# A change to a kernel

A Trainium2 kernel in raw Bass. Each change is traced through the code before it is run; then its result is given, and at the end why.

## The inputs

From the reference program:

~~~python
kernel_name = 'mk_xattn_ffn_d1_seqx_r8_ed7b4d'
~~~

The reference program's inputs, by name, type and shape:

~~~text
x: float32 [2, 512, 128]
ctx_1024: float32 [2, 32, 128]
L0_xattn_Wq: float32 [128, 128]
L0_xattn_bq: float32 [128]
L0_xattn_Wk: float32 [128, 128]
L0_xattn_bk: float32 [128]
L0_xattn_Wv: float32 [128, 128]
L0_xattn_bv: float32 [128]
L0_xattn_Wo: float32 [128, 128]
L0_xattn_bo: float32 [128]
L0_ffn_gate_weight: float32 [32, 128]
L0_ffn_e_score_correction_bias: float32 [32]
L0_ffn_experts_gate_up: float32 [32, 128, 128]
L0_ffn_experts_down: float32 [32, 128, 64]
L0_ffn_shared_gate_w: float32 [128, 128]
L0_ffn_shared_up_w: float32 [128, 128]
L0_ffn_shared_down_w: float32 [128, 128]
~~~

## The kernel

This version passes the check below. Parts that the changes do not touch are left out, as marked.

~~~python
from contextlib import ExitStack
import concourse.bass as bass
from concourse import mybir
F32 = mybir.dt.float32
F32R = mybir.dt.float32r
BF16 = mybir.dt.bfloat16
ALU = mybir.AluOpType
ACT = mybir.ActivationFunctionType
AXIS_X = mybir.AxisListType.X
P = 128
B = 2
SEQ = 512
TPB = SEQ // P
T = B * SEQ
HEADS, HD, KEYS = 16, 8, 32
HPG = P // KEYS
HG = HEADS // HPG
EXPERTS, GROUPS, TOP_GROUPS, TOP_K = 32, 8, 4, 6
# ... lines 19 to 21 left out
PAIRS = EXPERTS // 2
W_GU, W_D = 2 * P, P
W_PAIR = W_GU + W_D
# ... lines 25 to 27 left out
STEADY = 11
NEAR = (8, 4)
# ... lines 30 to 36 stand in the diff
    first, last = PAIRS + 1, PAIRS + NEAR[1] + 1
    if first <= n <= last:
        return tuple(m for m in (n - 1, n) if m >= first and (m < n or n == last))
# ... lines 40 to 43 left out
W_CUTS = [0, 3, 6, 11, PAIRS + 1]
EPS = 1e-5
# ... lines 46 to 49 left out
def columns(names):
    at, where = 0, {}
    for name, n in names:
        where[name] = (at, at + n)
# ... lines 54 to 56 left out
SMALL_CUTS = [0, SMALL_AT["wv"][0], SMALL_W]
def xattn_moe(nc, x_tok, small_in, weights_in, route_rows, out_t):
    ctx = ExitStack()
    with ctx:
        def sb(name, shape, dt=F32):
            return ctx.enter_context(nc.sbuf_tensor(name, shape, dt))
        def sem(name):
            return ctx.enter_context(nc.semaphore(name))
        routes = sb("routes", [P, SLOTS * SEQ])
        x, xn, xb, inverse, y = (routes[:, n * T:(n + 1) * T] for n in range(5))
        probs = routes[:, 5 * T:(5 + HG) * T].rearrange("p (b g s) -> p b g s", b=B, g=HG)
        small = sb("small", [P, SMALL_W])
        raw_w = sb("raw_w", [P, (PAIRS + 1) * W_PAIR])
        def part(name):
            return small[:, SMALL_AT[name][0]:SMALL_AT[name][1]]
        eps_col = sb("eps_col", [P, 1])
        act_scratch = sb("act_scratch", [P, 1])
        warm = sb("warm", [P, SEQ], BF16)
        ident = sb("ident", [P, P])
# ... lines 76 to 83 left out
        kblk_hi = sb("kblk_hi", [P, B, HEADS, KEYS], F32R)
        kblk_lo = sb("kblk_lo", [P, B, HEADS, KEYS], F32R)
        v_rep = sb("v_rep", [P, B, P])
# ... lines 87 to 93 stand in the diff
        xn_lo = sb("xn_lo", [P, T], F32R)
        q_hi = sb("q_hi", [P, T], F32R)
        q_lo = sb("q_lo", [P, T], F32R)
        smax = sb("smax", [P, B * TPB, P])
        smax_t = sb("smax_t", [P, T], F32R)
        v_own = sb("v_own", [P, B, HG, ROWS])
        att_t = sb("att_t", [P, T])
        stats2 = sb("stats2", [P, B * TPB, 6])
        mv2 = sb("mv2", [P, TPB, 2])
        rstd2 = sb("rstd2", [P, B * TPB])
        minus_half = sb("minus_half", [P, TPB])
        var_eps = sb("var_eps", [P, B * TPB])
        yn = sb("yn", [P, T])
        yn_hi = sb("yn_hi", [P, T], F32R)
        yn_lo = sb("yn_lo", [P, T], F32R)
        gate_hi = sb("gate_hi", [P, EXPERTS], F32R)
        gate_lo = sb("gate_lo", [P, EXPERTS], F32R)
# ... lines 111 to 123 left out
        comb_t = sb("comb_t", [P, SEQ], F32R)
        comb_rows = sb("comb_rows", [EXPERTS, T])
        w_hi = [sb(f"w_hi{p}", [P, W_PAIR], F32R) for p in range(PAIRS + 1)]
        w_lo = [sb(f"w_lo{p}", [P, W_PAIR], F32R) for p in range(PAIRS + 1)]
        nmr = sb("nmr", [P, B * TPB])
        nmr2 = sb("nmr2", [P, B * TPB])
        act_g = [sb(f"act_g{j}", [P, SEQ]) for j in range(2)]
        h = [sb(f"h{j}", [P, SEQ]) for j in range(H_BUFS)]
# ... lines 132 to 141 stand in the diff
            return raw_w[:, ring_at(n):ring_at(n) + SEQ]
# ... lines 143 to 153 stand in the diff
        router_bank = [bank[7], bank[7]]
        acc = [bank[0], bank[1]]
# ... lines 156 to 161 stand in the diff
        small_in_s = [sem(f"small_in{n}") for n in range(2)]
        w_in = [sem(f"w_in{n}") for n in range(len(W_CUTS) - 1)]
        rows_out = per_batch("rows_out")
# ... lines 165 to 175 left out
        xb_ready = per_batch("xb_ready")
# ... lines 177 to 180 left out
        rstd2_ready = per_batch("rstd2_ready")
# ... lines 182 to 185 left out
        std_ready = per_batch("std_ready")
        k_hi_ready = sem("k_hi_ready")
        xn_act_ready = per_batch("xn_act_ready")
        xn_hi_ready = per_batch("xn_hi_ready")
        q_hi_ready = per_batch("q_hi_ready")
# ... lines 191 to 197 stand in the diff
        comb_hi_ready = sem("comb_hi_ready")
        comb_rows_ready = per_batch("comb_rows_ready")
# ... lines 200 to 203 left out
        vec_step = sem("vec_step")
        var_ready = per_batch("var_ready")
        nmr_ready = per_batch("nmr_ready")
# ... lines 207 to 212 stand in the diff
        att_ready = per_batch("att_ready")
        y_ready = per_batch("y_ready")
        var2_ready = per_batch("var2_ready")
        nmr2_ready = per_batch("nmr2_ready")
        yn_lo_ready = per_batch("yn_lo_ready")
        comb_ready = per_batch("comb_ready")
        comb_lo_ready = sem("comb_lo_ready")
        gu_ready = sem("gu_ready")
        h_ready = sem("h_ready")
        last_gu_ready = sem("last_gu_ready")
        kv_done = sem("kv_done")
        xn_t_done = per_batch("xn_t_done")
        q_done = per_batch("q_done")
# ... lines 226 to 229 left out
        proj_done = per_batch("proj_done")
# ... lines 231 to 251 left out
        def tile_of(tensor, b, t, w=P):
            i = b * TPB + t
            return tensor[:, i * w:(i + 1) * w]
        def row(tensor, b):
            return tensor[:, b * SEQ:(b + 1) * SEQ]
        def stretch(tensor, b, lo, hi):
            return tensor[:, b * SEQ + lo * P:b * SEQ + hi * P]
        def slot(s):
            return routes[:, s * SEQ:(s + 1) * SEQ]
        SLOTS_OF = [list(range(10, 10 + FAR[0])), [1, 3, 5, 7, 9, 6, 8, 0, 2, 4] + list(range(10, FAR[1]))]
        def keys_of(keys, b):
            return keys[:, b * KEYS:(b + 1) * KEYS].bitcast(F32).unsqueeze(1).broadcast_to([P, HEADS, KEYS])
        def moments_of(b):
# ... lines 265 to 270 stand in the diff
            return router_bank[b][:, 0:TPB * GROUPS].rearrange("p (t g) -> p t g", t=TPB)
        def chosen_scale(b):
# ... lines 273 to 279 left out
        def _(sp):
            for n in range(2):
                sp.dma_start(row(x, n), x_tok[:, n * SEQ:(n + 1) * SEQ]).then_inc(x_in[n], 16)
                lo, hi = SMALL_CUTS[n:n + 2]
                sp.dma_start(small[:, lo:hi], small_in[:, lo:hi]).then_inc(small_in_s[n], 16)
            for n, (lo, hi) in enumerate(zip(W_CUTS, W_CUTS[1:])):
                sp.dma_start(raw_w[:, lo * W_PAIR:hi * W_PAIR],
                             weights_in[:, lo * W_PAIR:hi * W_PAIR]).then_inc(w_in[n], 16)
            def rows(b):
                sp.wait_ge(comb_rows_ready[b], 1)
                sp.dma_start(row(route_rows, b), row(comb_rows, b)).then_inc(rows_out[b], 16)
# ... lines 291 to 312 left out
        def _(pool):
            steps = [0]
            def step(ins):
                steps[0] += 1
                ins.then_inc(pool_step, 1)
                pool.wait_ge(pool_step, steps[0])
            nc.gpsimd.memset(eps_col[:], EPS).then_inc(eps_set, 1)
# ... lines 320 to 334 left out
            nc.gpsimd.affine_select(out=neg_pick_r[:].rearrange("p g (h k) -> p g h k", h=HPG),
                                    in_=neg_pick[:].rearrange("p g (h k) -> p g h k", h=HPG),
                                    compare_op=ALU.is_equal, fill=0.0, base=0,
                                    pattern=[[-ROWS, HG], [-1, HPG], [0, KEYS]],
                                    channel_multiplier=1).then_inc(neg_pick_set, 1)
            step(nc.gpsimd.memset(minus_half[:], -0.5))
            nc.gpsimd.memset(smax[:], 0.0).then_inc(smax_set, 1)
            def keys_high(b):
                nc.gpsimd.tensor_tensor(kblk_hi[:, b], keys_of(k_hi, b), head_mask(),
                                        ALU.mult).then_inc(kblk_hi_ready[b], 1)
            def keys_low(b):
                pool.wait_ge(kv_read, 1)
                nc.gpsimd.tensor_tensor(kblk_lo[:, b], keys_of(k_lo, b), head_mask(),
                                        ALU.mult).then_inc(kblk_lo_ready[b], 1)
            def values(b):
                pool.wait_ge(kv_read, 2)
                mask = local_head[:].rearrange("p h d -> p (h d)").unsqueeze(1).broadcast_to([P, HG, HPG * HD])
                nc.gpsimd.tensor_tensor(v_own[:, b], v_rep[:, b].rearrange("p (g c) -> p g c", g=HG), mask,
                                        ALU.mult).then_inc(v_own_ready[b], 1)
            def with_bias(b):
                pool.wait_ge(small_in_s[1], 16)
                pool.wait_ge(x_in[b], 16)
                nc.gpsimd.tensor_tensor(row(xb, b).rearrange("p (t f) -> p t f", t=TPB),
                                        row(x, b).rearrange("p (t f) -> p t f", t=TPB),
# ... lines 359 to 365 stand in the diff
                v = slice(b * TPB + lo, b * TPB + hi)
                pool.wait_ge(var2_ready[b], count)
                nc.gpsimd.tensor_tensor(rstd2[:, v], var_eps[:, v], minus_half[:, lo:hi],
                                        ALU.pow).then_inc(rstd2_ready[b], 1)
            def gated(n):
                pool.wait_ge(silu_ready, n + 1)
                pool.wait_ge(up_read, n)
                nc.gpsimd.tensor_tensor(gu(n), gu(n), act_g[n % 2][:], ALU.mult).then_inc(gu_pool_ready, 1)
            def low_part(n):
                pool.wait_ge(h_hi_ready, n + 1)
                nc.gpsimd.tensor_tensor(h_lo[n % 2], product_of(n), h_hi[n % 2].bitcast(F32),
                                        ALU.subtract).then_inc(h_lo_ready, 1)
# ... lines 378 to 380 left out
            keys_high(0)
# ... lines 382 to 397 stand in the diff
            step(nc.gpsimd.affine_select(out=pick, in_=pick, compare_op=ALU.not_equal, fill=1.0, base=0,
                                         pattern=[[-2, NEAR[0]], [-1, 2], [0, INTER]], channel_multiplier=1))
# ... lines 400 to 406 stand in the diff
            low_weights(13)
            gated(2)
            low_weights(14)
# ... lines 410 to 420 left out
        def _(act):
            tables = [0]
            def load_table(func):
                if tables[0]:
                    act.wait_ge(table, tables[0])
                tables[0] += 1
                nc.scalar.activation(act_scratch[:], eps_col[:], func).then_inc(table, 1)
# ... lines 428 to 434 stand in the diff
                    i = b * TPB + t
                    nc.scalar.activation(tile_of(xn, b, t), tile_of(x, b, t), ACT.Identity, bias=nmr[:, i:i + 1],
                                         scale=rstd[:, i:i + 1]).then_inc(xn_act_ready[b], 1)
            def normalise_again(b, tiles, count):
                act.wait_ge(nmr2_ready[b], count)
                for t in tiles:
                    i = b * TPB + t
                    nc.scalar.activation(tile_of(yn, b, t), tile_of(y, b, t), ACT.Identity, bias=nmr2[:, i:i + 1],
                                         scale=rstd2[:, i:i + 1]).then_inc(yn_ready[b], 1)
            def evacuate(dst, src, wait, n, ready):
                act.wait_ge(wait, n)
                nc.scalar.activation(dst, src, ACT.Copy).then_inc(ready, 1)
            def query(b):
                act.wait_ge(q_done[b], 1)
                nc.scalar.activation(row(q_hi, b), q_bank[b][:], ACT.Identity,
                                     bias=part("bq")).then_inc(q_hi_ready[b], 1)
            def exps(b, g):
                act.wait_ge(score_t_done[b], g + 1)
                nc.scalar.activation(probs[:, b, g], shift_bank[b][g][:], ACT.Exp,
                                     scale=HD ** -0.5).then_inc(probs_ready[b], 1)
            def sigmoid(b):
                act.wait_ge(logits_done[b], 1)
                nc.scalar.activation(row(score_t, b), router_bank[b][0:EXPERTS, :],
# ... lines 458 to 464 stand in the diff
                                         ACT.Copy).then_inc(w_hi_ready, 1)
# ... lines 466 to 470 left out
            def up_out(n):
                act.wait_ge(up_done, n + 1)
                act.wait_ge(w_lo_ready, split_under(n))
                nc.scalar.activation(gu(n), up_bank[n % 2][:], ACT.Copy).then_inc(up_read, 1)
            def high_part(n):
# ... lines 476 to 481 left out
                nc.scalar.activation(h_hi[n % 2], product_of(n), ACT.Copy).then_inc(h_hi_ready, 1)
# ... lines 483 to 493 left out
            deviation(0)
            act.wait_ge(kv_done, 1)
# ... lines 496 to 501 stand in the diff
            load_table(ACT.Exp)
# ... lines 503 to 537 stand in the diff
            silu(6)
# ... lines 539 to 543 left out
            silu(8)
            high_part(4)
            high_weights(16)
            high_part(5)
            normalise_again(1, range(TPB), 1)
            silu(9)
            high_part(6)
            evacuate(row(yn_hi, 1), yn_bank[1][0][:], yn_t_done[1], 1, yn_hi_ready[1])
            high_part(7)
# ... lines 553 to 558 left out
            for n in range(STEADY, UNITS):
# ... lines 560 to 567 left out
                if n == PAIRS + LAG + 1:
                    act.wait_ge(down_done, PAIRS + 1)
                    nc.scalar.activation(row(result, 0), acc[0][:], ACT.Copy).then_inc(result_ready[0], 1)
            act.wait_ge(down_done, UNITS + 1)
            for half in range(2):
                nc.scalar.activation(stretch(result, 1, 2 * half, 2 * half + 2),
                                     acc[1][:, 2 * half * P:2 * (half + 1) * P],
                                     ACT.Copy).then_inc(result_ready[1 + half], 1)
            act.wait_ge(result_ready[2], 1)
            act.dma_start(stretch(out_t, 1, 2, 4), stretch(result, 1, 2, 4)).then_inc(out_done, 16)
        @block.vector
        def _(dve):
            steps = [0]
            def mark(ins):
                steps[0] += 1
                ins.then_inc(vec_step, 1)
            def settle():
                dve.wait_ge(vec_step, steps[0])
            def step(ins):
                mark(ins)
                settle()
            def moments(src, st, out, b, lo=0, hi=TPB):
                for t in range(lo, hi):
                    mark(nc.vector.bn_stats(st[:, b * TPB + t], tile_of(src, b, t)))
                settle()
                for t in range(lo, hi):
                    last = nc.vector.bn_aggr(out[:, t], st[:, b * TPB + t])
                return last
            def reciprocal_deviation(b):
# ... lines 597 to 628 stand in the diff
                cols = slice(b * SEQ + 2 * half * P, b * SEQ + 2 * (half + 1) * P)
                dve.wait_ge(av_done[b][half], 1)
                step(nc.vector.reciprocal(inverse[:, cols], where[:, 2 * P:4 * P]))
                nc.vector.tensor_tensor(att_t[:, cols], where[:, 0:2 * P], inverse[:, cols],
                                        ALU.mult).then_inc(att_ready[b], 1)
            def residual(b, lo, hi, count):
                dve.wait_ge(proj_done[b], count)
                dve.wait_ge(xb_ready[b], 1)
                nc.vector.tensor_tensor(stretch(y, b, lo, hi), proj_bank[b][lo // 2][:, lo * P:hi * P],
                                        stretch(xb, b, lo, hi), ALU.add).then_inc(y_ready[b], 1)
                dve.wait_ge(y_ready[b], count)
                mark(moments(y, stats2, moments_of(b), b, lo, hi))
                settle()
                v = slice(b * TPB + lo, b * TPB + hi)
                nc.vector.tensor_scalar(var_eps[:, v], moments_of(b)[:, lo:hi, 1], EPS, 0.0, ALU.add,
                                        ALU.add).then_inc(var2_ready[b], 1)
            def shift_again(b, lo, hi, count):
                v = slice(b * TPB + lo, b * TPB + hi)
                dve.wait_ge(rstd2_ready[b], count)
                nc.vector.scalar_tensor_tensor(nmr2[:, v], moments_of(b)[:, lo:hi, 0], -1.0, rstd2[:, v], ALU.mult,
                                               ALU.mult).then_inc(nmr2_ready[b], 1)
            def normalise_again(b, tiles, count):
                dve.wait_ge(rstd2_ready[b], count)
                for t in tiles:
                    i = b * TPB + t
                    nc.vector.tensor_scalar(tile_of(yn, b, t), tile_of(y, b, t), mv2[:, t, 0:1], rstd2[:, i:i + 1],
                                            ALU.subtract, ALU.mult).then_inc(yn_ready[b], 1)
            def route_groups(b):
                dve.wait_ge(score_back[b], 1)
                step(nc.vector.tensor_tensor(sfc[:, b], router_scores(b),
                                             part("ebias").unsqueeze(1).broadcast_to([P, TPB, EXPERTS]), ALU.add))
# ... lines 660 to 696 left out
            def route_low(b):
                dve.wait_ge(comb_hi_ready, b + 1)
                nc.vector.tensor_tensor(comb_t[EXPERTS:2 * EXPERTS, :], router_bank[b][0:EXPERTS, :],
                                        comb_t[0:EXPERTS, :].bitcast(F32), ALU.subtract).then_inc(comb_lo_ready, 1)
            def gated(n):
                dve.wait_ge(silu_ready, n + 1)
                dve.wait_ge(up_done, n + 1)
                out = gu(n) if n == 0 or spread_out(n) else up_bank[n % 2][:]
                if n < RING:
                    dve.wait_ge(w_lo_ready, split_under(n))
                elif spread_out(n):
                    dve.wait_ge(h_ready, n - RING)
                nc.vector.tensor_tensor(out, up_bank[n % 2][:], act_g[n % 2][:], ALU.mult).then_inc(gu_ready, 1)
            def weighted(n):
# ... lines 711 to 720 left out
                    route = slot(SLOTS_OF[b][i])
# ... lines 722 to 728 stand in the diff
            step(nc.vector.tensor_copy(wq_hi[:], part("wq")))
            dve.wait_ge(k_hi_ready, 1)
            nc.vector.scalar_tensor_tensor(k_lo[:], k_ps[:, 0:B * KEYS], part("bk"), k_hi[:].bitcast(F32),
                                           ALU.add, ALU.subtract).then_inc(kv_read, 1)
# ... lines 733 to 757 stand in the diff
            normalise_again(0, (0, 1), 1)
            shift_again(0, 2, 4, 2)
            low_of(stretch(yn_lo, 0, 0, 2), stretch(yn_hi, 0, 0, 2), yn_bank[0][0][:, 0:2 * P], yn_hi_ready[0], 1,
# ... lines 761 to 774 stand in the diff
            gated(5)
            weighted(2)
            gated(6)
            weighted(3)
            residual(1, 0, 4, 1)
            weighted(4)
            gated(7)
            weighted(5)
            gated(8)
            weighted(6)
            shift_again(1, 0, 4, 1)
            weighted(7)
            gated(9)
            weighted(8)
            low_of(row(yn_lo, 1), row(yn_hi, 1), yn_bank[1][0][:], yn_hi_ready[1], 1, yn_lo_ready[1])
# ... lines 790 to 810 left out
            for half in range(2):
                cols = slice(half * 2 * P, (half + 1) * 2 * P)
                nc.vector.tensor_tensor(h[n % H_BUFS][:, cols], up_bank[n % 2][:, cols], act_g[n % 2][:, cols],
                                        ALU.mult).then_inc(last_gu_ready, 1)
        @block.tensor
        def _(pe):
# ... lines 817 to 821 left out
            def turn(where, src, b, lo, hi):
                for t in range(lo, hi):
                    last = nc.tensor.transpose(where[:, t * P:(t + 1) * P], tile_of(src, b, t), ident[:])
                return last
            def query_high(b):
# ... lines 827 to 833 stand in the diff
                low(q_bank[b][:], (wq_hi[:], wq_lo[:]), (row(xn_hi, b), row(xn_lo, b))).then_inc(q_done[b], 1)
            def scores(b, t):
                if t == 0:
                    pe.wait_ge(q_hi_ready[b], 1)
                    pe.wait_ge(kblk_hi_ready[b], 1)
                    if b == 0:
                        pe.wait_ge(kv_read, 1)
# ... lines 841 to 852 stand in the diff
                    last.then_inc(smax_t_done[b], 1)
# ... lines 854 to 857 left out
            def query_for(tensor, b, g):
                return tensor[rows_of(g), b * SEQ:(b + 1) * SEQ]
# ... lines 860 to 866 stand in the diff
                    pe.wait_ge(smax_ready[1], 3)
                for g in range(HG):
# ... lines 869 to 873 left out
            def shifted_low(b):
                pe.wait_ge(q_lo_ready[b], 1)
# ... lines 876 to 878 left out
            def shift(b):
                pe.wait_ge(neg_pick_set, 1)
                pe.wait_ge(smax_t_ready[b], 1)
                for g in range(HG):
                    nc.tensor.matmul(shift_bank[b][g][:], neg_pick_r[rows_of(g), g], query_for(smax_t, b, g),
                                     start=False, stop=True).then_inc(score_t_done[b], 1)
            def head_sums(b, half):
                pe.wait_ge(v_own_ready[b], 1)
                pe.wait_ge(probs_ready[b], HG)
                if half == 0:
                    pe.wait_ge(*((xn_lo_ready[1], 1) if b == 0 else (smax_t_ready[b], 1)))
                tokens = slice(2 * half * P, 2 * (half + 1) * P)
                for g in range(HG):
                    rows = slice(g * ROWS, (g + 1) * ROWS)
                    nc.tensor.matmul(sum_bank[b][half][rows, 0:2 * P], v_own[:, b, g], probs[:, b, g, tokens],
                                     start=True, stop=True)
                for g in range(HG):
                    rows = slice(g * ROWS, (g + 1) * ROWS)
                    last = nc.tensor.matmul(sum_bank[b][half][rows, 2 * P:4 * P],
                                            local_head[:].rearrange("p h d -> p (h d)"), probs[:, b, g, tokens],
                                            start=True, stop=True)
                last.then_inc(av_done[b][half], 1)
            def project(b, lo, hi, count):
                pe.wait_ge(att_ready[b], count)
                for t in range(lo, hi):
                    last = nc.tensor.matmul(proj_bank[b][lo // 2][:, t * P:(t + 1) * P], tile_of(att_t, b, t), part("wo"),
                                            start=True, stop=True)
                last.then_inc(proj_done[b], 1)
            def turn_yn(b, lo, hi):
# ... lines 908 to 917 stand in the diff
                out, lhs_t, rhs = router_bank[b][0:EXPERTS, :], (gate_hi[:], gate_lo[:]), (row(yn_hi, b), row(yn_lo, b))
# ... lines 919 to 921 left out
            def turn_scores(b):
                pe.wait_ge(sigmoid_ready[b], 1)
                for t in range(TPB):
                    last = nc.tensor.transpose(router_scores(b)[:, t], tile_of(score_t, b, t), ident[0:EXPERTS, 0:EXPERTS])
                last.then_inc(score_back[b], 1)
            def turn_rows(b):
                pe.wait_ge(comb_ready[b], 1)
                for t in range(TPB):
                    last = nc.tensor.transpose(router_bank[b][0:EXPERTS, t * P:(t + 1) * P], comb[:, b, t], ident[:])
                last.then_inc(comb_rows_done[b], 1)
            def inject(b):
                pe.wait_ge(y_ready[b], 2 - b)
# ... lines 934 to 939 left out
            def gate(n):
                b, pair = unit(n)
                if n == 0:
                    pe.wait_ge(yn_hi_ready[0], 2)
                    pe.wait_ge(probs_ready[1], 2)
# ... lines 945 to 956 left out
                low(gate_bank[n % 2][:], *operands).then_inc(gate_done, 1)
# ... lines 958 to 964 stand in the diff
                    pe.wait_ge(up_read, n - 2)
# ... lines 966 to 1012 left out
            turn(xn_bank[0], xn, 0, 2, 4).then_inc(xn_t_done[0], 1)
            pe.wait_ge(small_in_s[1], 16)
            for b in range(B):
                last = nc.tensor.matmul(v_ps[:, b * P:(b + 1) * P], part("ctx4T")[:, b * P:(b + 1) * P],
                                        part("wv"), start=True, stop=True)
            last.then_inc(kv_done, 1)
# ... lines 1019 to 1028 left out
            pe.wait_ge(xn_act_ready[1], TPB)
            turn(xn_bank[1], xn, 1, 0, 4).then_inc(xn_t_done[1], 1)
# ... lines 1031 to 1061 stand in the diff
            gate_up(4)
            gate(5)
            turn_rows(0)
            up(5)
            gate(6)
# ... lines 1067 to 1073 stand in the diff
            down(1)
            spread(4)
# ... lines 1076 to 1145 left out
~~~

## The check

Each version is built for the chip and then run in the instruction-level simulator with its race detector on. The run must end, and the outputs must be finite and agree with the reference within bounds. A version can fail by a data race, a semaphore race, a deadlock, NaN or inf, wrong values, a read of memory that it has not written, or a refusal by the build. The simulator fills memory that was never written with NaN and refuses most reads of bytes that still belong to an earlier tile. The race detector takes semaphore waits and drains, with what follows from them, as order. Queue order serves between TensorE's matmuls and transposes, except in the row-tile case below; on another engine it does not order a compute instruction's write after an earlier compute instruction's read, whatever the distance. It also counts as data races, when nothing orders them, two engines on one PSUM bank and 32-partition quadrant, reads included; two matmuls from different row tiles of one tiling mode into one bank and quadrant; and two Pool instructions in which different Q7 cores both read or both write the same 16 partitions, the cores being counted from each operand's start partition. A wait on an engine's compute instruction covers its earlier compute instructions. Most reads of SBUF or PSUM bytes last written under another tensor's name are refused, padding included.

## Change 1, to the kernel above

~~~diff
--- before.py
+++ after.py
@@ -30,7 +30,6 @@
 FAR = tuple(PAIRS - n for n in NEAR)
 RING = NEAR[0] + 1
 H_BUFS = 3
-DVE_HIGH = (1, 2)
 RAW_DOWN = (UNITS - B, UNITS - 1)
 ROWS = P // HG
 def weighted_at(n):
@@ -87,7 +86,7 @@
         wq_hi = sb("wq_hi", [P, P], F32R)
         wq_lo = sb("wq_lo", [P, P], F32R)
         stats = sb("stats", [P, B * TPB, 6])
-        mv = sb("mv", [P, B * TPB, 2])
+        mv = sb("mv", [P, TPB, 2])
         std = sb("std", [P, B * TPB])
         rstd = sb("rstd", [P, B * TPB])
         xn_hi = sb("xn_hi", [P, T], F32R)
@@ -132,10 +131,6 @@
         h_hi = [q_hi[:, j * SEQ:(j + 1) * SEQ] for j in range(2)]
         h_lo = [q_lo[:, j * SEQ:(j + 1) * SEQ] for j in range(2)]
         result = att_t
-        def high_weight_at(pair):
-            if pair in DVE_HIGH:
-                return w_hi_dve_ready, DVE_HIGH.index(pair) + 1
-            return w_hi_ready, pair + 1 - len([p for p in DVE_HIGH if p < pair])
         def ring_at(n):
             return W_PAIR + n % RING * SEQ
         def gu(n):
@@ -143,11 +138,11 @@
         def split_under(n):
             return (ring_at(n) + SEQ - 1) // W_PAIR + 1
         bank = [ctx.enter_context(nc.psum_tensor(f"bank{i}", [P, SEQ], F32)) for i in range(8)]
-        k_ps, v_ps = bank[6], bank[5]
+        k_ps, v_ps = bank[6], bank[1]
         xn_bank = [bank[0], bank[0]]
-        q_bank = [bank[2], bank[1]]
+        q_bank = [bank[2], bank[6]]
         smax_bank = [bank[1], bank[1]]
-        shift_bank = [[bank[4], bank[5], bank[2], bank[3]], [bank[5], bank[2], bank[3], bank[6]]]
+        shift_bank = [[bank[4], bank[5], bank[2], bank[3]], [bank[5], bank[2], bank[3], bank[7]]]
         sum_bank = [[bank[0], bank[4]], [bank[1], bank[5]]]
         proj_bank = [[bank[0], bank[4]], [bank[1], bank[1]]]
         yn_bank = [[bank[0], bank[4]], [bank[1], bank[1]]]
@@ -156,6 +151,8 @@
         gate_bank = [bank[2], bank[4]]
         up_bank = [bank[6], bank[3]]
         spread_bank = bank[5]
+        def score_bank(b, t):
+            return bank[6 + (b + t) % 2]
         def per_batch(name):
             return [sem(f"{name}_b{b}") for b in range(B)]
         x_in = per_batch("x_in")
@@ -191,7 +188,6 @@
         smax_t_ready = per_batch("smax_t_ready")
         probs_ready = per_batch("probs_ready")
         w_hi_ready = sem("w_hi_ready")
-        w_hi_dve_ready = sem("w_hi_dve_ready")
         yn_ready = per_batch("yn_ready")
         yn_hi_ready = per_batch("yn_hi_ready")
         sigmoid_ready = per_batch("sigmoid_ready")
@@ -207,6 +203,8 @@
         xn_dve_ready = sem("xn_dve_ready")
         kv_read = sem("kv_read")
         small_hi_ready = sem("small_hi_ready")
+        gate_hi_ready = sem("gate_hi_ready")
+        gate_lo_ready = sem("gate_lo_ready")
         xn_lo_ready = per_batch("xn_lo_ready")
         q_lo_ready = per_batch("q_lo_ready")
         smax_ready = per_batch("smax_ready")
@@ -265,6 +263,10 @@
             if b:
                 return bank[1][:, 0:2 * TPB].rearrange("p (t c) -> p t c", t=TPB)
             return mv2[:]
+        def first_moments(b):
+            if b:
+                return bank[1][:, SEQ // 2:SEQ // 2 + 2 * TPB].rearrange("p (t c) -> p t c", t=TPB)
+            return mv[:]
         def router_scores(b):
             return router_bank[b][:, SEQ // 2:SEQ // 2 + TPB * EXPERTS].rearrange("p (t e) -> p t e", t=TPB)
         def group_marks(b):
@@ -359,7 +361,7 @@
                                         part("bo").unsqueeze(1).broadcast_to([P, TPB, P]),
                                         ALU.add).then_inc(xb_ready[b], 1)
             def low_weights(pair):
-                pool.wait_ge(*high_weight_at(pair))
+                pool.wait_ge(w_hi_ready, pair + 1)
                 nc.gpsimd.tensor_tensor(w_lo[pair][:], raw_w[:, pair * W_PAIR:(pair + 1) * W_PAIR],
                                         w_hi[pair][:].bitcast(F32), ALU.subtract).then_inc(w_lo_ready, 1)
             def deviation(b, lo, hi, count):
@@ -382,16 +384,15 @@
             keys_low(0)
             keys_high(1)
             keys_low(1)
+            with_bias(0)
             values(0)
-            with_bias(0)
             values(1)
+            pool.wait_ge(gate_hi_ready, 1)
+            nc.gpsimd.tensor_tensor(gate_lo[:], part("gate"), gate_hi[:].bitcast(F32),
+                                    ALU.subtract).then_inc(gate_lo_ready, 1)
             with_bias(1)
             nc.gpsimd.memset(g_max[:], SENTINEL).then_inc(pads_set, 1)
             nc.gpsimd.memset(masked[:], SENTINEL).then_inc(pads_set, 1)
-            for pair in range(8):
-                low_weights(pair)
-            deviation(0, 0, 2, 1)
-            deviation(0, 2, 4, 2)
             nc.gpsimd.tensor_copy(comb_t[:], warm[:]).then_inc(comb_pad_set, 1)
             pool.wait_ge(xn_t_done[1], 1)
             step(nc.gpsimd.memset(pick, 0.0))
@@ -400,7 +401,11 @@
             nc.gpsimd.affine_select(out=pick_r[:], in_=pick, compare_op=ALU.not_equal, fill=1.0, base=-EXPERTS,
                                     pattern=[[-2, NEAR[0]], [-1, 2], [0, INTER]],
                                     channel_multiplier=1).then_inc(pick_set, 1)
-            for pair in range(8, 13):
+            for pair in range(3):
+                low_weights(pair)
+            deviation(0, 0, 2, 1)
+            deviation(0, 2, 4, 2)
+            for pair in range(3, 13):
                 low_weights(pair)
             low_part(0)
             gated(1)
@@ -428,7 +433,7 @@
             def deviation(b):
                 v = slice(b * TPB, (b + 1) * TPB)
                 act.wait_ge(var_ready[b], 1)
-                nc.scalar.activation(std[:, v], mv[:, v, 1], ACT.Sqrt, bias=eps_col[:]).then_inc(std_ready[b], 1)
+                nc.scalar.activation(std[:, v], first_moments(b)[:, :, 1], ACT.Sqrt, bias=eps_col[:]).then_inc(std_ready[b], 1)
             def normalise(b, tiles):
                 act.wait_ge(nmr_ready[b], 1)
                 for t in tiles:
@@ -458,7 +463,7 @@
                                      ACT.Sigmoid).then_inc(sigmoid_ready[b], 1)
             def high_weights(*pairs):
                 for pair in pairs:
-                    if pair in W_CUTS or pair == DVE_HIGH[-1] + 1:
+                    if pair in W_CUTS:
                         act.wait_ge(w_in[[lo <= pair for lo in W_CUTS].index(False) - 1], 16)
                     at = pair * W_PAIR
                     nc.scalar.activation(w_hi[pair][:], raw_w[:, at:at + W_PAIR],
@@ -496,6 +501,8 @@
             nc.scalar.activation(k_hi[:], k_ps[:, 0:B * KEYS], ACT.Identity, bias=part("bk")).then_inc(k_hi_ready, 1)
             normalise(0, (2, 3))
             evacuate(row(xn_hi, 0), xn_bank[0][:], xn_t_done[0], 1, xn_hi_ready[0])
+            act.wait_ge(small_in_s[1], 16)
+            nc.scalar.activation(gate_hi[:], part("gate"), ACT.Copy).then_inc(gate_hi_ready, 1)
             query(0)
             deviation(1)
             normalise(1, range(TPB))
@@ -503,35 +510,34 @@
             evacuate(row(xn_hi, 1), xn_bank[1][:], xn_t_done[1], 1, xn_hi_ready[1])
             evacuate(row(smax_t, 0), smax_bank[0][:], smax_t_done[0], 1, smax_t_ready[0])
             high_weights(0)
-            exps(0, 0)
-            query(1)
-            for g in range(1, HG):
+            for g in range(HG):
                 exps(0, g)
-            high_weights(3, 4, 5, 6, 7, 8)
-            high_weights(9)
+            high_weights(1, 2, 3, 4)
             evacuate(row(smax_t, 1), smax_bank[1][:], smax_t_done[1], 1, smax_t_ready[1])
-            high_weights(10)
             for g in range(HG):
                 exps(1, g)
+            load_table(ACT.Sigmoid)
             evacuate(stretch(yn_hi, 0, 0, 2), yn_bank[0][0][:, 0:2 * P], yn_t_done[0], 1, yn_hi_ready[0])
             normalise_again(0, (2, 3), 1)
             evacuate(stretch(yn_hi, 0, 2, 4), yn_bank[0][1][:, 2 * P:4 * P], yn_t_done[0], 2, yn_hi_ready[0])
-            load_table(ACT.Sigmoid)
-            high_weights(11)
+            high_weights(5)
+            high_weights(6)
             sigmoid(0)
             load_table(ACT.Silu)
-            high_weights(12)
             silu(0)
+            high_weights(7)
             silu(1)
+            high_weights(8, 9)
             high_part(0)
             up_out(1)
-            high_weights(13)
+            high_weights(10, 11)
             silu(2)
             up_out(2)
-            high_weights(14)
+            high_weights(12, 13)
             silu(3)
             up_out(3)
             silu(4)
+            high_weights(14)
             route_high(0)
             silu(5)
             rows(0)
@@ -597,32 +603,29 @@
                 v = slice(b * TPB, (b + 1) * TPB)
                 dve.wait_ge(std_ready[b], 1)
                 step(nc.vector.reciprocal(rstd[:, v], std[:, v]))
-                nc.vector.scalar_tensor_tensor(nmr[:, v], mv[:, v, 0], -1.0, rstd[:, v], ALU.mult,
+                nc.vector.scalar_tensor_tensor(nmr[:, v], first_moments(b)[:, :, 0], -1.0, rstd[:, v], ALU.mult,
                                                ALU.mult).then_inc(nmr_ready[b], 1)
             def normalise(b, tiles):
                 for t in tiles:
                     i = b * TPB + t
-                    nc.vector.tensor_scalar(tile_of(xn, b, t), tile_of(x, b, t), mv[:, i, 0:1], rstd[:, i:i + 1],
+                    nc.vector.tensor_scalar(tile_of(xn, b, t), tile_of(x, b, t), mv[:, t, 0:1], rstd[:, i:i + 1],
                                             ALU.subtract, ALU.mult).then_inc(xn_dve_ready, 1)
             def low_of(lo, hi, src, hi_ready, count, ready):
                 dve.wait_ge(hi_ready, count)
                 nc.vector.tensor_tensor(lo, src, hi.bitcast(F32), ALU.subtract).then_inc(ready, 1)
+            def query_high(b):
+                dve.wait_ge(q_done[b], 1)
+                nc.vector.tensor_scalar(row(q_hi, b), q_bank[b][:], part("bq"), None, ALU.add).then_inc(q_hi_ready[b], 1)
             def query_low(b):
                 dve.wait_ge(q_hi_ready[b], 1)
                 nc.vector.scalar_tensor_tensor(row(q_lo, b), q_bank[b][:], part("bq"), row(q_hi, b).bitcast(F32),
                                                ALU.add, ALU.subtract).then_inc(q_lo_ready[b], 1)
-            def high_weights(*pairs):
-                for pair in pairs:
-                    if pair in W_CUTS or pair == DVE_HIGH[0]:
-                        dve.wait_ge(w_in[[lo <= pair for lo in W_CUTS].index(False) - 1], 16)
-                    at = pair * W_PAIR
-                    nc.vector.tensor_copy(w_hi[pair][:], raw_w[:, at:at + W_PAIR]).then_inc(w_hi_dve_ready, 1)
             def score_max(b, t):
                 dve.wait_ge(score_done[b], t + 1)
                 if b == 0 and t == 0:
                     dve.wait_ge(smax_set, 1)
                 nc.vector.tensor_reduce(out=smax[:, b * TPB + t].rearrange("p (g r) -> p g r", g=HG)[:, :, 0:HPG],
-                                        in_=bank[6 + t % 2][:].rearrange("p (g h k) -> p g h k", g=HG, k=KEYS),
+                                        in_=score_bank(b, t)[:].rearrange("p (g h k) -> p g h k", g=HG, k=KEYS),
                                         op=ALU.max, axis=AXIS_X).then_inc(smax_ready[b], 1)
             def attended(b, half):
                 where = sum_bank[b][half]
@@ -722,7 +725,7 @@
                 product = gu(n) if spread_out(n) else up_bank[n % 2][:]
                 nc.vector.tensor_tensor(h[n % H_BUFS][:], product, route, ALU.mult).then_inc(h_ready, 1)
             dve.wait_ge(x_in[0], 16)
-            moments(x, stats, mv[:, 0:TPB], 0).then_inc(var_ready[0], 1)
+            moments(x, stats, first_moments(0), 0).then_inc(var_ready[0], 1)
             reciprocal_deviation(0)
             normalise(0, (0, 1))
             dve.wait_ge(small_in_s[0], 16)
@@ -733,25 +736,21 @@
             nc.vector.tensor_tensor(wq_lo[:], part("wq"), wq_hi[:].bitcast(F32), ALU.subtract).then_inc(small_hi_ready, 1)
             low_of(row(xn_lo, 0), row(xn_hi, 0), xn_bank[0][:], xn_hi_ready[0], 1, xn_lo_ready[0])
             dve.wait_ge(x_in[1], 16)
-            moments(x, stats, mv[:, TPB:B * TPB], 1).then_inc(var_ready[1], 1)
+            dve.wait_ge(kv_done, 2)
+            moments(x, stats, first_moments(1), 1).then_inc(var_ready[1], 1)
             query_low(0)
             reciprocal_deviation(1)
-            dve.wait_ge(kv_done, 2)
             dve.wait_ge(small_in_s[1], 16)
             nc.vector.tensor_tensor(v_rep[:], v_ps[:, 0:B * P].rearrange("p (b f) -> p b f", b=B),
                                     part("bv").unsqueeze(1).broadcast_to([P, B, P]), ALU.add).then_inc(kv_read, 1)
             for t in range(TPB):
                 score_max(0, t)
-            high_weights(*DVE_HIGH)
             low_of(row(xn_lo, 1), row(xn_hi, 1), xn_bank[1][:], xn_hi_ready[1], 1, xn_lo_ready[1])
-            step(nc.vector.tensor_copy(gate_hi[:], part("gate")))
-            nc.vector.tensor_tensor(gate_lo[:], part("gate"), gate_hi[:].bitcast(F32),
-                                    ALU.subtract).then_inc(small_hi_ready, 1)
+            query_high(1)
             query_low(1)
-            for t in range(3):
+            for t in range(TPB):
                 score_max(1, t)
             attended(0, 0)
-            score_max(1, 3)
             attended(0, 1)
             residual(0, 0, 2, 1)
             residual(0, 2, 4, 2)
@@ -761,14 +760,14 @@
                    yn_lo_ready[0])
             low_of(stretch(yn_lo, 0, 2, 4), stretch(yn_hi, 0, 2, 4), yn_bank[0][1][:, 2 * P:4 * P], yn_hi_ready[0], 2,
                    yn_lo_ready[0])
-            gated(0)
+            attended(1, 0)
+            attended(1, 1)
             dve.wait_ge(pads_set, 2)
             route_groups(0)
+            gated(0)
             mark_groups(0)
             route_experts(0)
             route_weights(0)
-            attended(1, 0)
-            attended(1, 1)
             route_low(0)
             gated(4)
             weighted(1)
@@ -827,7 +826,7 @@
                 pe.wait_ge(small_hi_ready, 1)
                 pe.wait_ge(xn_hi_ready[b], 1)
                 if b:
-                    pe.wait_ge(smax_t_ready[0], 1)
+                    pe.wait_ge(smax_ready[0], 3)
                 high(q_bank[b][:], (wq_hi[:], wq_lo[:]), (row(xn_hi, b), row(xn_lo, b)))
             def query_low(b):
                 pe.wait_ge(xn_lo_ready[b], 1)
@@ -841,12 +840,16 @@
                 if t >= 2:
                     pe.wait_ge(smax_ready[b], t - 1)
                 elif b:
-                    pe.wait_ge(smax_ready[0], 3 + t)
-                nc.tensor.matmul(bank[6 + t % 2][:], tile_of(q_hi, b, t), kblk_hi[:, b].rearrange("p h k -> p (h k)"),
+                    pe.wait_ge(*((smax_ready[0], TPB) if t == 0 else (q_lo_ready[1], 1)))
+                nc.tensor.matmul(score_bank(b, t)[:], tile_of(q_hi, b, t), kblk_hi[:, b].rearrange("p h k -> p (h k)"),
                                  start=True, stop=True).then_inc(score_done[b], 1)
             def turn_max(b, t):
-                if t == 0 and b:
-                    pe.wait_ge(q_lo_ready[1], 1)
+                if t == 0:
+                    if b == 0:
+                        pe.wait_ge(kv_read, 2)
+                        pe.wait_ge(nmr_ready[1], 1)
+                    else:
+                        pe.wait_ge(smax_t_ready[0], 1)
                 pe.wait_ge(smax_ready[b], t + 1)
                 last = nc.tensor.transpose(smax_bank[b][:, t * P:(t + 1) * P], smax[:, b * TPB + t], ident[:])
                 if t == TPB - 1:
@@ -860,7 +863,6 @@
             def shifted_high(b):
                 pe.wait_ge(kblk_lo_ready[b], 1)
                 if b == 0:
-                    pe.wait_ge(kv_read, 2)
                     pe.wait_ge(q_lo_ready[0], 1)
                 else:
                     pe.wait_ge(probs_ready[0], HG)
@@ -908,10 +910,10 @@
                 pe.wait_ge(yn_ready[b], hi)
                 turn(yn_bank[b][lo // 2], yn, b, lo, hi).then_inc(yn_t_done[b], 1)
             def logits(b):
-                pe.wait_ge(small_hi_ready, 2)
+                pe.wait_ge(gate_lo_ready, 1)
                 pe.wait_ge(yn_hi_ready[b], 2 - b)
                 if b == 0:
-                    pe.wait_ge(smax_ready[1], TPB)
+                    pe.wait_ge(probs_ready[1], HG)
                 else:
                     pe.wait_ge(comb_rows_ready[0], 1)
                     pe.wait_ge(comb_lo_ready, 1)
@@ -958,7 +960,7 @@
             def up(n):
                 b, pair = unit(n)
                 if n == 0:
-                    pe.wait_ge(probs_ready[1], 4)
+                    pe.wait_ge(smax_ready[1], TPB)
                 elif n == 1:
                     pe.wait_ge(probs_ready[1], 3)
                 elif ahead(n - 2):
@@ -1031,31 +1033,32 @@
             scores(0, 3)
             for t in range(TPB):
                 turn_max(0, t)
-            shift(0)
             query_high(1)
             query_low(1)
+            shift(0)
             scores(1, 0)
             scores(1, 1)
+            scores(1, 2)
+            scores(1, 3)
             head_sums(0, 0)
             head_sums(0, 1)
-            scores(1, 2)
-            scores(1, 3)
-            project(0, 0, 2, 1)
-            project(0, 2, 4, 2)
             shifted_high(1)
             shifted_low(1)
             for t in range(TPB):
                 turn_max(1, t)
+            project(0, 0, 2, 1)
             shift(1)
+            project(0, 2, 4, 2)
             turn_yn(0, 0, 2)
+            head_sums(1, 0)
             turn_yn(0, 2, 4)
-            head_sums(1, 0)
             head_sums(1, 1)
             logits(0)
             gate_up(0)
             inject(0)
             gate_up(1)
             turn_scores(0)
+            project(1, 0, 4, 2)
             gate_up(2)
             gate_up(3)
             down(0)
@@ -1067,7 +1070,6 @@
             spread(1)
             up(6)
             spread(2)
-            project(1, 0, 4, 2)
             gate(7)
             spread(3)
             up(7)
~~~

### Trace

1. The hunks in order.
- DVE_HIGH removed, with `high_weight_at`, `w_hi_dve_ready` and the DVE `high_weights`.
- `mv` shrinks to `[P, TPB, 2]`; `first_moments(1)` is bank 1, columns 256:264.
- Banks: `v_ps` 5→1, `q_bank[1]` 1→6, `shift_bank[1][3]` 6→7; scores use `bank[6 + (b + t) % 2]`.
- New semaphores `gate_hi_ready`, `gate_lo_ready`.
- Pool: `low_weights` waits `w_hi_ready, pair + 1`; `with_bias(0)` moves, `gate_lo` is added, and the pick block moves ahead of `low_weights(0)`.
- ACT: `gate_hi` copy added, `query(1)` gone, high weights and the Sigmoid table reordered.
- DVE: `kv_done` wait moves ahead of `moments(1)`; `query_high(1)` added; `attended(1, *)` moves before `route_groups(0)`, `gated(0)` after it.
- PE: new waits in `query_high`, `scores`, `turn_max`, `logits`, `up(0)`, and one removed in `shifted_high`; `query(1)` goes before `shift(0)`, and head sums and `project(1, 0, 4, 2)` move.

2. Bank 1, early life. The v matmuls write columns 0:256 and bring `kv_done` to 2. DVE waits `kv_done, 2` before its `bn_aggr` writes to columns 256:264, so PE and DVE do not meet. ACT `deviation(1)` reads column 1 of each pair after `var_ready[1]`. Could DVE read `v_ps` in the same bank meanwhile? Between them DVE runs `query_low(0)` on bank 2, then `reciprocal_deviation(1)`, which waits `std_ready[1]`; ACT's read has completed. The `v_rep` add comes after.

3. Next owner of bank 1: `turn_max(0, 0)` waits `kv_read, 2` (k_lo gives 1, v_rep gives 2) and `nmr_ready[1]`, the last read of the moments. `turn_max(1, 0)` waits `smax_t_ready[0]`. `head_sums(1, 0)` waits `smax_t_ready[1]`. `project(1, 0, 4, 2)` waits `att_ready[1]` 2. From there to `residual(1, 0, 4, 1)` the printed PE lines write `acc[0]`, bank 0, and others, not bank 1. Each handover has its wait.

4. Operand rules for the moments. fp32 writes into PSUM by VectorE are legal, and `scalar_tensor_tensor` for `nmr` has one PSUM tensor and SBUF `rstd`. The Trainium skill's PSUM page limits a VectorE instruction to one PSUM tensor input; that holds. `mv[:, t, 0:1]` is used by `normalise(0, (0, 1))` only, inside four rows; batch 1 is normalised by ACT from `nmr`.

5. Bank 6. `k_ps` is read by ACT then DVE; `scores(0, 0)` waits `kv_read, 1`. Batch 0 uses 6, 7, 6, 7. `query_high(1)` writes bank 6 after `smax_ready[0]` 3, meaning t=2, the last bank 6 reader, has finished. DVE `query_high(1)` waits `q_done[1]`, writes `q_hi`, and increments `q_hi_ready[1]`; `query_low(1)` waits for it, so read-after-write on one engine is closed. Batch 1 uses 7, 6, 7, 6: t=0 waits `smax_ready[0]` 4 (t=3 held bank 7); t=1 waits `q_lo_ready[1]`; t=2 waits `smax_ready[1]` 1; t=3 waits 2. `up(0)` into bank 6 waits `smax_ready[1]` 4. All match.

6. Bank 7. `shifted_high(1)` waits `smax_ready[1]` 3, so t=2 in bank 7 has been read. Does anything clear its written bits before the `start=False` of `shift(1)`? Between them stand `turn_max(1, *)` in bank 1 and `project(0, 0, 2, 1)` in bank 0: no. For batch 0, the query matmuls now before `shift(0)` write bank 6, not 4, 5, 2, 3. `logits(0)` in bank 7 waits `probs_ready[1]` HG = 4, after exps(1, 3). Banks 2 and 3 keep the counts 2 and 3 for gate 0 and up 1.

7. Removed `kv_read, 2` in `shifted_high(0)`: it guarded `v_ps` in bank 5. `v_ps` is in bank 1 now and the same wait stands in `turn_max`.

8. `small_hi_ready` now reaches only 1. Printed waiters: `query_high` wants 1, and `logits` now wants `gate_lo_ready`. ACT writes `gate_hi` after `small_in_s[1]`; Pool subtracts after `gate_hi_ready`. F32R outputs on both engines already exist in `w_hi` and `w_lo`, and GpSimd touches SBUF only.

9. High weights on ACT: 0; 1–4; 5; 6; 7; 8, 9; 10, 11; 12, 13; 14, later 16, with 15 in lines left out. `w_hi_ready` counts in pair order, so `pair + 1` is right. DMA waits fall at 0, 3, 6, 11.

10. Pool's moved pick block. `pick` is not printed; it keeps its wait on `xn_t_done[1]`. Formerly low weights 0–7 and both deviations preceded it and brought further order. Would `pick_r` overlay something still read? It is written as `pick_r[:]`, as allocated tensors are, but its declaration is left out and nothing printed shows an overlay. `comb_t` is its own tensor.

11. Cycle search, Pool against ACT. Pool runs low weights 3–12 before `low_part(0)` and `gated(1)`; pair 12 needs ACT past `high_part(0)`, `up_out(1)`, `silu(2)`, `up_out(2)`. `high_part(0)` needs the product of `gated(0)`, a DVE instruction waiting w_lo 3: (384+511)//384+1 = 3. `up_out(1)` needs 1407//384+1 = 4, `up_out(2)` 1919//384+1 = 5. `silu(2)` reuses `act_g[0]`, read by DVE. Only `silu(3)` needs Pool's `gated(1)`, and it follows pairs 12, 13. `silu(4)` needs Pool `gated(2)`, which sits behind pair 13 and not 14. No cycle.

12. Cycle search, DVE against PE. `gated(0)` now follows `route_groups(0)`, which needs `score_back[0]`. PE issues `turn_scores(0)` after gate_up(1), before `gate_up(2)`, the first that needs bank 6 from `gated(0)`. ACT does `sigmoid(0)` before `silu(0)`. `project(1, 0, 4, 2)` needs both `attended(1)` calls; these need `head_sums(1, *)`, earlier on PE, and precede `route_groups(0)` on DVE. `scores(1, 2)` and `(1, 3)` before `head_sums(0, 0)` need only score maxima, ahead of `attended(0, 0)` on DVE. It unwinds.

13. Early chain: `turn_max(0, 0)` needs `nmr_ready[1]`, thus ACT `deviation(1)` after `query(0)`, thus `q_done[0]`, earlier on PE. DVE's `kv_done, 2` needs the second transpose of xn 0 and `small_in_s[1]`; nothing there waits for DVE's later work.

14. `h_hi` overlays `q_hi`, whose row 1 is now written by DVE. ACT's `high_part` follows exps(1, 3), which follow `score_t_done[1]` and all PE reads of `q_hi`. `h_lo` by Pool waits `h_hi_ready`. The write-after-write is ordered through PE.

15. Weighing: each moved bank has a matching wait, and SBUF shrinks by 32 bytes a partition. The riskiest new access is the batch 1 moments sharing bank 1 with `v_ps`; `dve.wait_ge(kv_done, 2)`, `std_ready[1]` and `pe.wait_ge(nmr_ready[1], 1)` close it. What remains is the unseen placement of `pick_r`. The forecast is that the version passes.

Verdict before the run: it passes the check (chance of passing: 83 in 100).

### Result

The version passed the check.

## Why change 1 passed

A near version failed with a data race:

~~~text
PsumBankConflict: PSUM bank conflict (core 0): DVE WRITE(bank1) and the earlier PE WRITE(bank1) both use PSUM bank 1, partitions 0-31, and nothing orders them: the earlier instruction is PE instruction #18 and engine DVE is only synchronized with PE instructions through #16.
Prior Instruction I-1076 :  PE Matmult out=[dt.float32@bank1_set+128:[[512, 128], [1, 128]]] in=[dt.float32@small_set+514:[[1090, 128], [1, 128]], dt.float32@small_set+128:[[1090, 128], [1, 128]]] start_tensor_calc=True stop_tensor_calc=True tile_size=(128, 128) tile_position=(0, 0)  update:S[kv_done]++1
[cut]
~~~

From that version to this one (the hunks that bear on the fault; 16 others are left out):

~~~diff
--- before.py
+++ after.py
@@ -722,8 +737,8 @@
             low_of(row(xn_lo, 0), row(xn_hi, 0), xn_bank[0][:], xn_hi_ready[0], 1, xn_lo_ready[0])
             dve.wait_ge(x_in[1], 16)
+            dve.wait_ge(kv_done, 2)
             moments(x, stats, first_moments(1), 1).then_inc(var_ready[1], 1)
             query_low(0)
             reciprocal_deviation(1)
-            dve.wait_ge(kv_done, 2)
             dve.wait_ge(small_in_s[1], 16)
             nc.vector.tensor_tensor(v_rep[:], v_ps[:, 0:B * P].rearrange("p (b f) -> p b f", b=B),
~~~

The place most easily broken is bank 1, where the change puts both `v_ps` and `first_moments(1)`. PE writes columns 0:256 with the v matmuls, and DVE's `bn_aggr` writes columns 256:264 of the same bank. Disjoint columns give no protection: the check counts two engines on one bank and quadrant as a race, and the Trainium skill's PSUM page says to guard by bank and quadrant, not by address. The line that orders them is `dve.wait_ge(kv_done, 2)`, placed before `moments(x, stats, first_moments(1), 1)`.

In the near version that wait stood after `reciprocal_deviation(1)`. Its message names a DVE write to bank 1 against the earlier PE Matmult that carries `update:S[kv_done]++1`, with DVE synchronized only through PE #16 while the matmul is #18. The DVE instruction is not printed; it is likely the first `bn_aggr` into bank 1. The near version also differs in 16 hunks that are left out here, but the moved wait is the difference that orders this pair.

Afterwards `act.wait_ge(var_ready[b], 1)`, `dve.wait_ge(std_ready[b], 1)` and, in `turn_max`, the waits on `kv_read` 2 and `nmr_ready[1]` hand the bank on.

The trace in hindsight. The forecast was right. Step 2 decided it by placing `kv_done, 2` before the `bn_aggr` writes; step 3 closed the handover to `turn_max`.

Step 11 is false in "Only `silu(3)` needs Pool's `gated(1)`": `act_g[n % 2]` makes `silu(3)` reuse `act_g[1]`, but DVE's `weighted(1)`, whose product `high_part(1)` needs, also needs Pool's `gated(1)`, and `low_part(0)` needs `high_part(0)`. The no-cycle conclusion stands.

Steps 9, 10 and 11 rested partly on left-out lines: pair 15, the `pick_r` declaration, and the `silu` body. The pass settles the doubts over `pick_r` and the slot cycle for the check only; a chip run was not run.

To carry over. When a change places a small VectorE result in a PSUM bank that TensorE also writes, check that a wait on the matmuls' completion stands before the first VectorE access, even if the columns are disjoint.
